# A change to a kernel

A Trainium2 kernel in raw Bass. Each change is traced through the code before it is run; then its result is given, and at the end why.

## The inputs

The reference program's inputs, by name, type and shape:

~~~text
L0_attn_a_x: float32 [16, 256, 128]
L0_attn_a_Wq: float32 [128, 128]
L0_attn_a_bq: float32 [128]
L0_attn_a_Wk: float32 [128, 128]
L0_attn_a_bk: float32 [128]
L0_attn_a_Wv: float32 [128, 128]
L0_attn_a_bv: float32 [128]
L0_attn_a_Wp: float32 [128, 128]
L0_attn_a_bp: float32 [128]
L0_attn_b_Wq: float32 [128, 128]
L0_attn_b_bq: float32 [128]
L0_attn_b_Wk: float32 [128, 128]
L0_attn_b_bk: float32 [128]
L0_attn_b_Wv: float32 [128, 128]
L0_attn_b_bv: float32 [128]
L0_attn_b_Wo: float32 [128, 128]
L0_attn_b_bo: float32 [128]
L0_attn_b_rel_emb: float32 [257, 8]
L0_ffn_gate_weight: float32 [8, 128]
L0_ffn_w1: float32 [8, 512, 128]
L0_ffn_b1: float32 [8, 512]
L0_ffn_w2: float32 [8, 128, 512]
L0_ffn_b2: float32 [8, 128]
~~~

## The kernel

This version passes the check below. Parts that the changes do not touch are left out, as marked.

~~~python
from contextlib import ExitStack
import concourse.bass as bass
from concourse import mybir
F32 = mybir.dt.float32
F16 = mybir.dt.float16
I32 = mybir.dt.int32
ALU = mybir.AluOpType
ACT = mybir.ActivationFunctionType
AX = mybir.AxisListType
P = 128
B, T, D = 16, 256, 128
NT = B * T
TILES = NT // P
HEADS, DH = 16, 8
G = 4
SLOTS = HEADS // G
KH = T // P
NB = 2
PAIRS = B // NB
GT = NB * T
QH = T // 2
QCOLS = NB * HEADS * QH
EXPERTS, HID = 8, 512
HC = HID // P
BLOCKS = NT // 512
GATED = 4 * 128 * 6
EPS = 1e-5
REL = 2 * T - 1
REL_MAX = 128
MROW = 24
MSCALE = 256.0
SCALE = float(DH) ** -0.5
ONE = 2
BLK = 10
# ... lines 35 to 49 left out
        self.stats = sem("stats")
        self.col = sem("col")
        self.sqrt = sem("sqrt")
        self.rstd = sem("rstd")
        self.cols = sem("cols")
# ... lines 55 to 57 left out
        self.high = sem("high")
        self.low = sem("low")
        self.logit = sem("logit")
        self.logit_out = sem("logit_out")
class Attention:
    def __init__(self, sem):
        self.bias = sem("bias")
# ... lines 65 to 68 left out
        self.qm = sem("qm")
# ... lines 70 to 81 left out
        self.s2 = sem("s2")
        self.exp = sem("exp")
        self.pv = sem("pv")
# ... lines 85 to 91 left out
        self.x_new = sem("x_new")
# ... lines 93 to 96 left out
        self.step = sem("step")
# ... lines 98 to 100 left out
        self.raw = sem("raw")
        self.w_high = sem("w_high")
# ... lines 103 to 108 left out
        self.high = sem("high")
# ... lines 110 to 113 left out
        self.low = sem("low")
        self.begun = [self.gelu, self.gated, self.b2_used, self.mm2, self.low]
def network(nc, x, wa, wb, bias_a, bias_b, bv_a, bv_b, bp_a, bp_b, rel, masks, ident, gate, w1, b1, w2, b2, out):
    with ExitStack() as ctx:
        def sb(name, shape, dt):
            return ctx.enter_context(nc.sbuf_tensor(name, shape, dt))
        xs = sb("xs", [P, NT], F32)
        xh = sb("xh", [P, NT], F16)
        xl = sb("xl", [P, NT], F16)
        stats = sb("stats", [P, TILES, 6], F32)
        lnv = sb("lnv", [P, 8, TILES], F32)
        ident32 = sb("ident32", [P, P], F32)
# ... lines 126 to 138 left out
        gth = sb("gth", [P, EXPERTS], F16)
        gtl = sb("gtl", [P, EXPERTS], F16)
# ... lines 141 to 144 left out
        w1h, w1l, w2h, w2l = (share[:, 4096 * n:4096 * n + 4096] for n in range(4))
        qm = [share[:, 8192 * n:8192 * n + 8192] for n in range(2)]
        ks = [sb(f"ks{n}", [P, SLOTS * GT], F16) for n in range(2)]
        qs = sb("qs", [P, SLOTS * GT], F16)
# ... lines 149 to 160 left out
        lg = sb("lg", [P, TILES * EXPERTS], F32)
# ... lines 162 to 165 left out
        big = sb("big", [P, 32768], F16)
        raw1 = big[:, 0:8192].bitcast(F32)
        raw2 = big[:, 8192:16384].bitcast(F32)
# ... lines 169 to 179 left out
        hl2 = big[:, 16384:20480]
        gst = big[:, 20480:20544].bitcast(F32)
        gtt = big[0:EXPERTS, 20544:21568].bitcast(F32)
        xn = big[:, 28672:30720].bitcast(F32).rearrange("p (a b) -> p a b", a=2)
        zt = big[:, 31232:31744].bitcast(F32)
        junk = [big[:, 31744 + 256 * n:32000 + 256 * n] for n in range(3)]
        ps = ctx.enter_context(nc.psum_tensor("ps", [P, 8, 512], F32))
        def region(u):
            return ps[:, 2 + u % 3, :]
        def sem(phase):
            return lambda name: ctx.enter_context(nc.semaphore(f"{phase}_{name}"))
        su = Setup(sem("setup"))
        LN = [LayerNorm(sem(f"ln{n}")) for n in range(4)]
        AT = [Attention(sem(f"attn{n}")) for n in "ab"]
        TH = [Threshold(sem(f"thr{n}")) for n in range(2)]
        FF = [Experts(sem(f"ffn{n}")) for n in range(2)]
        out_done = ctx.enter_context(nc.semaphore("out_done"))
# ... lines 197 to 199 left out
        def since(eng, sem, n):
            if not isinstance(n, int) or n > 0:
                eng.wait_ge(sem, n)
# ... lines 203 to 232 left out
        QUERIES = range(4)
        KEYS_VALUES = range(4, 10)
        def beside(p, qh, projections, rel_on):
            t, pn = 2 * p + qh + 1, p + 1 + qh
            return [("relative", k, t) for k in range(16)] * rel_on + [("first", k, t) for k in range(16)] \
                + [("project", k, pn) for k in projections[:2]] + [("maxima", 0, t)] \
                + [("project", k, pn) for k in projections[2:]]
        def before(rel_on):
            return [("project", k, 0) for k in range(10)] + beside(0, -1, [], rel_on) + [("project", k, 1) for k in QUERIES]
        def portion(v, part, items, projections):
            early, late = len(projections[:2]), len(projections[2:])
            n = len(items) - early - late - 1
            if v < 6:
                c = 2 * v + part
                return range(n * c // 12, n * (c + 1) // 12 + (early + 1 if c == 11 else 0))
            n += early + 1
            return range(n + late * (v - 6) // 2, n + late * (v - 5) // 2) if part else []
        def bank(n):
            return ps[:, (0, 1, 5)[n % 3], :]
        def pe_setup(pe):
            pe.wait_ge(su.consts, 176)
            pe.wait_ge(su.weights, 48)
            for k in range(2 * BLK):
                raw = rawa if k < BLK else rawb
                if k == 0:
                    pe.wait_ge(su.binar, 1)
                if k >= 2:
                    pe.wait_ge(su.evac, k - 1)
                kk = k % BLK
                nc.tensor.transpose(ps[:, k % 2, 0:P], raw[:, kk * P:kk * P + P], ident32[:]).then_inc(su.tr, 1)
        def groups(first, rest):
            return [(first, 0), (first, 1)], [(rest, 0), (first, 2), (rest, 1), (first, 3)], [(rest, 6), (rest, 7)]
        def pe_ln(pe, s, logits):
            def transposes(n, j):
                pe.wait_ge(s.normed, n + 1)
                pe.wait_ge(s.normed2, n + 1)
                since(pe, s.low, n - 1)
                for t in range(4):
                    m = nc.tensor.transpose(ps[:, j, t * P:t * P + P], xn[:, j, t * P:t * P + P], ident32[:])
                m.then_inc(s.tr, 1)
            def scores(n, j):
                if not logits:
                    return
                pe.wait_ge(s.low, n + 1)
                for t in range(4):
                    c = (n * 4 + t) * P
                    o = ps[:, 2, bass.ds((n * 4 + t) * EXPERTS, EXPERTS)]
                    nc.tensor.matmul(o, xh[:, bass.ds(c, P)], gth[:], start=True, stop=False)
                    nc.tensor.matmul(o, xh[:, bass.ds(c, P)], gtl[:], start=False, stop=False)
                    m = nc.tensor.matmul(o, xl[:, bass.ds(c, P)], gth[:], start=False, stop=True)
                m.then_inc(s.logit, 1)
            begin, loop, end = groups(transposes, scores)
            for stage, n in begin:
                stage(n, n % 2)
            with pe.Fori(0, 3) as i:
                for stage, n in loop:
                    stage(2 * i + n, n % 2)
            for stage, n in end:
                stage(n, n % 2)
        def pe_attn(pe, a):
            s = AT[a]
            rel_on = a == 1
# ... lines 295 to 354 left out
            def work(items, n, p, par, qh):
                if n >= 3:
                    left(*items[n - 3])
                kind, k, x = items[n]
                if kind == "project":
                    prep(bank(n), k, x)
                elif kind == "relative":
                    relative(bank(n), k, p, par, qh)
                elif kind == "first":
                    first_pass(bank(n), k, p, par, qh)
                else:
                    max_transpose(bank(n), x)
            def second_pass(v, t, par, qh):
                b, slot = v // 4, v % 4
                if v == 0:
                    pe.wait_ge(s.m_row, 16 * (t + 1))
                    if rel_on:
                        pe.wait_ge(s.e_low, 16 * (t + 1))
                for kh in range(KH):
                    u = KH * v + kh
                    if u == 0:
                        since(pe, s.exp, 16 * t)
                    elif u >= 3:
                        pe.wait_ge(s.exp, 16 * t + u - 2)
                    scores(region(u), b, slot, kh, par, qh, True).then_inc(s.s2, 1)
            def pv(v, t, p, par):
                b, slot = v // 4, v % 4
                pe.wait_ge(s.exp, 16 * t + 2 * v + 2)
                if slot == 0:
                    since(pe, s.o_copy, 2 * t + b)
                    pe.wait_ge(s.v_out, 4 * (p + 1))
                for kh in range(KH):
                    for g in range(G):
                        v0 = ((b * KH + kh) * HEADS + slot * G + g) * 32
                        m = nc.tensor.matmul(ps[32 * g:32 * g + 32, 6, slot * QH:slot * QH + QH], vp[par][:, v0:v0 + 32],
                                             pt[:, v % 4, (kh * G + g) * QH:(kh * G + g + 1) * QH], start=kh == 0,
                                             stop=kh == KH - 1, tile_position=(0, 32 * g))
                m.then_inc(s.pv, 1)
            def out_transpose(n):
                pe.wait_ge(s.o_copy, n + 1)
                since(pe, s.x_new, n)
                for slot in range(SLOTS):
                    m = nc.tensor.transpose(ps[:, 7, slot * QH:slot * QH + QH], osb[:, slot * QH:slot * QH + QH],
                                            ident32[:])
                m.then_inc(s.ot, 1)
            def back_transpose(n):
                pe.wait_ge(s.a, n + 1)
                nc.tensor.transpose(ps[:, 7, 0:P], asb[:], ident32[:]).then_inc(s.at, 1)
            def project(n):
                pe.wait_ge(s.at_copy, n + 1)
                nc.tensor.matmul(ps[:, 7, 0:P], ats[:], wpt[a][:], start=True, stop=True).then_inc(s.pp, 1)
            def step(p, par, qh, projections, first=False, ahead=True):
                t = 2 * p + qh
                pn, parn, qn = (p, par, 1) if qh == 0 else (p + 1, 1 - par, 0)
                items = beside(p, qh, projections, rel_on)
                for v in range(8):
                    second_pass(v, t, par, qh)
                    if v == 0 and ahead:
                        if qh == 0:
                            pe.wait_ge(s.evac, 8 * PAIRS if isinstance(p, int) and p == PAIRS - 1 else 8 * p + 12)
                        else:
                            pe.wait_ge(s.v_out, 4 * (p + 2))
                    for part in range(2):
                        if part == 0 and not first:
                            if v == 0:
                                pv(7, t - 1, p if qh else p - 1, par if qh else 1 - par)
                            if v == 1:
                                out_transpose(2 * t - 1)
                            if v == 2:
                                back_transpose(2 * t - 1)
                            if v == 3:
                                project(2 * t - 1)
                        if part == 0 and v == 5:
                            out_transpose(2 * t)
                        if part == 1 and v:
                            pv(v - 1, t, p, par)
                        if part == 1 and v == 6:
                            back_transpose(2 * t)
                        if part == 1 and v == 7:
                            project(2 * t)
                        for n in portion(v, part, items, projections) if ahead else []:
                            work(items, n, pn, parn, qn)
            pe.wait_ge(LN[2 * a].low, 8)
            items = before(rel_on)
            for n in range(len(items)):
                work(items, n, 0, 0, 0)
            step(0, 0, 0, KEYS_VALUES, first=True)
            with pe.Fori(0, PAIRS // 2 - 1) as i:
                for par in range(2):
                    step(2 * i + par, par, 1, QUERIES)
                    step(2 * i + par + 1, 1 - par, 0, KEYS_VALUES)
            last = PAIRS - 2
            step(last, 0, 1, [])
            step(last + 1, 1, 0, [])
            step(last + 1, 1, 1, [], ahead=False)
            t = 2 * PAIRS - 1
            pv(7, t, last + 1, 1)
            out_transpose(2 * t + 1)
            back_transpose(2 * t + 1)
            project(2 * t + 1)
        def pe_threshold(pe, s):
            pe.wait_ge(s.cnt, 1)
            nc.tensor.matmul(ps[:, 6, 0:1], ones16[:], cnt[:, 0:1], start=True, stop=True).then_inc(s.tot, 1)
            with pe.Fori(0, 15) as i:
                pe.wait_ge(s.cnt, 3 * i + 4)
                nc.tensor.matmul(ps[:, 6, 0:3], ones16[:], cnt[:], start=True, stop=True).then_inc(s.tot, 1)
            pe.wait_ge(s.cnt, 47)
            nc.tensor.matmul(ps[:, 6, 0:1], ones16[:], cnt[:, 0:1], start=True, stop=True).then_inc(s.tot, 1)
# ... lines 463 to 514 left out
        def _(pe):
            pe_setup(pe)
            pe.wait_ge(su.evac, 2 * BLK)
            pe.wait_ge(su.split, 1)
            pe_ln(pe, LN[0], False)
            pe_attn(pe, 0)
            pe_ln(pe, LN[1], True)
            pe_threshold(pe, TH[0])
            pe_ffn(pe, FF[0], LN[1])
            pe_ln(pe, LN[2], False)
            pe_attn(pe, 1)
            pe_ln(pe, LN[3], True)
            pe_threshold(pe, TH[1])
            pe_ffn(pe, FF[1], LN[3])
        def act_ln(act, s):
            def normalise(n, j):
                since(act, s.tr, n - 1)
                for t in range(2, 4):
                    k = n * 4 + t
                    m = nc.scalar.activation(xn[:, j, t * P:t * P + P], xs[:, bass.ds(k * P, P)], ACT.Identity,
                                             bias=lnv[:, 3, bass.ds(k, 1)], scale=lnv[:, 7, bass.ds(k, 1)])
                m.then_inc(s.normed2, 1)
            def high(n, j):
                act.wait_ge(s.tr, n + 1)
                nc.scalar.activation(xh[:, bass.ds(n * 512, 512)], ps[:, j, :], ACT.Copy).then_inc(s.high, 1)
            act.wait_ge(s.col, 1)
            nc.scalar.activation(lnv[:, 3, :], lnv[:, 2, :], ACT.Sqrt).then_inc(s.sqrt, 1)
            act.wait_ge(s.cols, 1)
            begin, loop, end = groups(normalise, high)
            for stage, n in begin:
                stage(n, n % 2)
            with act.Fori(0, 3) as i:
                for stage, n in loop:
                    stage(2 * i + n, n % 2)
            for stage, n in end:
                stage(n, n % 2)
        def act_attn(act, a):
            s = AT[a]
            rel_on = a == 1
            def evacuate(o, k, p):
                act.wait_ge(s.proj, 8 * p + k + 1)
                since(act, s.split, 8 * p + k - 3)
                nc.scalar.activation(x32[:, k % 4, :], o, ACT.Identity, bias=qkb[a][:, k:k + 1])\
                  .then_inc(s.evac, 1)
# ... lines 559 to 567 left out
            def work(items, n, qh):
                kind, k, x = items[n]
                if kind == "project" and k < 8:
                    evacuate(bank(n), k, x)
                elif kind == "relative":
                    relative_high(bank(n), k, x, qh)
# ... lines 574 to 580 left out
            def out_copy(n):
                act.wait_ge(s.pv, 4 * (n + 1))
                since(act, s.ot, n)
                nc.scalar.activation(osb[:], ps[:, 6, :], ACT.Copy).then_inc(s.o_copy, 1)
            def back_copy(n):
                act.wait_ge(s.at, n + 1)
                nc.scalar.activation(ats[:], ps[:, 7, 0:P], ACT.Copy).then_inc(s.at_copy, 1)
            def step(p, par, qh, projections, first=False, ahead=True):
                t = 2 * p + qh
                items = beside(p, qh, projections, rel_on)
                for v in range(8):
                    exponential(v, t)
                    if not first:
                        if v == 0:
                            out_copy(2 * t - 1)
                        if v == 2:
                            back_copy(2 * t - 1)
                    for part in range(2):
                        if part == 1 and v == 4:
                            out_copy(2 * t)
                        if part == 1 and v == 6:
                            back_copy(2 * t)
                        for n in portion(v, part, items, projections) if ahead else []:
                            work(items, n, 1 - qh)
            items = before(rel_on)
            for n in range(len(items)):
                work(items, n, 0)
            step(0, 0, 0, KEYS_VALUES, first=True)
            with act.Fori(0, PAIRS // 2 - 1) as i:
                for par in range(2):
                    step(2 * i + par, par, 1, QUERIES)
                    step(2 * i + par + 1, 1 - par, 0, KEYS_VALUES)
            last = PAIRS - 2
            step(last, 0, 1, [])
            step(last + 1, 1, 0, [])
            step(last + 1, 1, 1, [], ahead=False)
            out_copy(4 * PAIRS - 1)
            back_copy(4 * PAIRS - 1)
        def act_ffn(act, s):
            def gelu(i, e):
                for c in range(HC):
                    n = HC * (EXPERTS * i + e) + c
                    act.wait_ge(s.mm1, n + 1)
                    since(act, s.low, ONE + n - HC + 1)
                    nc.scalar.activation(h32[:, c * 512:c * 512 + 512], ps[:, c, :], ACT.Gelu_apprx_tanh,
                                         bias=b1s[:, e * HC + c:e * HC + c + 1]).then_inc(s.gelu, 1)
            gelu(0, 0)
            with act.Fori(0, BLOCKS - 1) as i:
                for e in range(1, EXPERTS + 1):
                    gelu(i + e // EXPERTS, e % EXPERTS)
            for e in range(1, EXPERTS):
                gelu(BLOCKS - 1, e)
        @block.scalar
        def _(act):
            act.wait_ge(su.weights, 48)
            act.wait_ge(su.ones, 5)
            nc.scalar.activation(sg, rawa, ACT.Sign).then_inc(su.sign, 1)
            for n in range(4):
                act_ln(act, LN[n])
                if n % 2:
                    act.wait_ge(FF[n // 2].raw, 32)
                    act.wait_ge(AT[n // 2].s2, 32 * PAIRS)
                    nc.scalar.activation(w1h, raw1, ACT.Copy).then_inc(FF[n // 2].w_high, 1)
                    nc.scalar.activation(w2h, raw2, ACT.Copy).then_inc(FF[n // 2].w_high, 1)
                if n % 2 == 0:
                    act_attn(act, n // 2)
                else:
                    act_ffn(act, FF[n // 2])
        def dve_setup(v):
            nc.vector.memset(vp[0][:], 0.0).then_inc(su.ones, 1)
            nc.vector.memset(vp[1][:], 0.0).then_inc(su.ones, 1)
            nc.vector.memset(ones16[:], 1.0).then_inc(su.ones, 1)
            v.wait_ge(su.ones, 3)
            for n in range(2):
                nc.vector.memset(vp[n][:].rearrange("p (n c) -> p n c", c=32)[:, :, 8:9], 1.0).then_inc(su.ones, 1)
            v.wait_ge(su.weights, 48)
            v.wait_ge(su.consts, 176)
            nc.vector.tensor_copy(ident16[:], ident32[:]).then_inc(su.alpha, 1)
            nc.vector.tensor_reduce(alpha[:], rawa.rearrange("p (n c) -> p n c", c=P), AX.X, ALU.add,
                                    apply_absolute_value=True).then_inc(su.alpha, 1)
            v.wait_ge(su.alpha, 2)
            nc.vector.tensor_scalar(alpha[:], alpha[:], 1.0 / D, None, ALU.mult).then_inc(su.alpha, 1)
            v.wait_ge(su.sign, 1)
            v.wait_ge(su.alpha, 3)
            nc.vector.tensor_tensor(sg, sg, rawa, ALU.subtract).then_inc(su.alpha, 1)
            v.wait_ge(su.alpha, 4)
            nc.vector.tensor_tensor(rawa, rawa, sg, ALU.add).then_inc(su.alpha, 1)
            v.wait_ge(su.alpha, 5)
            blocks = rawa.rearrange("p (n c) -> p n c", c=P)
            nc.vector.tensor_tensor(blocks, blocks, alpha[:].unsqueeze(2).broadcast_to([P, BLK, P]), ALU.mult)\
              .then_inc(su.binar, 1)
            for k in range(2 * BLK):
                a, kk = k // BLK, k % BLK
                v.wait_ge(su.tr, k + 1)
                src = ps[:, k % 2, 0:P]
                if kk < 9:
                    w = slice(kk * P, kk * P + P)
                    nc.vector.tensor_copy(wth[a][:, w], src).then_inc(su.alpha, 1)
                    v.wait_ge(su.alpha, 6 + 9 * a + kk)
                    nc.vector.tensor_tensor(wtl[a][:, w], src, wth[a][:, w], ALU.subtract).then_inc(su.evac, 1)
                else:
                    nc.vector.tensor_copy(wpt[a][:], src).then_inc(su.evac, 1)
            n = 5 + 18
            for hi, lo, raw in ((gth, gtl, gt32[:]),):
                nc.vector.tensor_copy(hi[:], raw).then_inc(su.alpha, 1)
                n += 1
                v.wait_ge(su.alpha, n)
                nc.vector.tensor_tensor(lo[:], raw, hi[:], ALU.subtract).then_inc(su.alpha, 1)
                n += 1
            nc.vector.tensor_copy(tmp16[:, 0:REL], rawr).then_inc(su.alpha, 1)
            n += 1
            v.wait_ge(su.alpha, n)
            nc.vector.scalar_tensor_tensor(out=relh[:], in0=tmp16[:, 0:REL], scalar=mask[:, 1:2], in1=rawr,
                                           op0=ALU.mult, op1=ALU.add).then_inc(su.split, 1)
        def statistics(k, s):
            nc.vector.bn_stats(stats[:, bass.ds(k, 1), :].rearrange("p a b -> p (a b)"), xs[:, bass.ds(k * P, P)])\
              .then_inc(s.stats, 1)
        def dve_ln(v, s, logits):
            v.wait_ge(s.stats, TILES)
            n = [0]
            def link(m):
                n[0] += 1
                m.then_inc(s.rstd, 1)
                v.wait_ge(s.rstd, n[0])
            me, ve, mo, vo = (stats[:, :, k] for k in (1, 2, 4, 5))
            c = [lnv[:, k, :] for k in range(8)]
            link(nc.vector.tensor_tensor(c[0], me, mo, ALU.add))
            link(nc.vector.tensor_tensor(c[1], me, mo, ALU.subtract))
            link(nc.vector.tensor_tensor(c[4], ve, vo, ALU.add))
            link(nc.vector.tensor_scalar(c[0], c[0], 0.5, None, ALU.mult))
            link(nc.vector.tensor_tensor(c[1], c[1], c[1], ALU.mult))
            link(nc.vector.tensor_scalar(c[4], c[4], 1.0 / D, EPS, ALU.mult, ALU.add))
            nc.vector.scalar_tensor_tensor(out=c[2], in0=c[1], scalar=0.25, in1=c[4], op0=ALU.mult, op1=ALU.add)\
              .then_inc(s.col, 1)
            v.wait_ge(s.sqrt, 1)
            link(nc.vector.reciprocal(c[5], c[3]))
            v.wait_ge(s.col, 1)
            link(nc.vector.tensor_tensor(c[6], c[5], c[5], ALU.mult))
            link(nc.vector.tensor_tensor(c[6], c[6], c[2], ALU.mult))
            link(nc.vector.tensor_scalar(c[6], c[6], -0.5, 1.5, ALU.mult, ALU.add))
            link(nc.vector.tensor_tensor(c[7], c[6], c[5], ALU.mult))
            nc.vector.scalar_tensor_tensor(out=c[3], in0=c[0], scalar=-1.0, in1=c[7], op0=ALU.mult, op1=ALU.mult)\
              .then_inc(s.cols, 1)
            def normalise(n, j):
                since(v, s.tr, n - 1)
                for t in range(2):
                    k = n * 4 + t
                    m = nc.vector.tensor_scalar(xn[:, j, t * P:t * P + P], xs[:, bass.ds(k * P, P)],
                                                lnv[:, 0, bass.ds(k, 1)], lnv[:, 7, bass.ds(k, 1)],
                                                ALU.subtract, ALU.mult)
                m.then_inc(s.normed, 1)
            def low(n, j):
                v.wait_ge(s.high, n + 1)
                nc.vector.tensor_tensor(xl[:, bass.ds(n * 512, 512)], ps[:, j, :], xh[:, bass.ds(n * 512, 512)],
                                        ALU.subtract).then_inc(s.low, 1)
            begin, loop, end = groups(normalise, low)
            for stage, n in begin:
                stage(n, n % 2)
            with v.Fori(0, 3) as i:
                for stage, n in loop:
                    stage(2 * i + n, n % 2)
            for stage, n in end:
                stage(n, n % 2)
            if logits:
                v.wait_ge(s.logit, 8)
                nc.vector.tensor_copy(lg[:], ps[:, 2, 0:TILES * EXPERTS]).then_inc(s.logit_out, 1)
        def dve_attn(v, a):
            s = AT[a]
            rel_on = a == 1
# ... lines 750 to 794 left out
            def work(items, n, par, qh):
                kind, k, x = items[n]
                if kind == "project":
                    prep(bank(n), k, x, par)
                elif kind == "relative":
                    relative_low(bank(n), k, x, qh)
                elif kind == "first":
                    reduce(bank(n), k, x)
                else:
                    maxima(bank(n), x)
            def normalise(n):
                v.wait_ge(s.ot, n + 1)
                o = ps[:, 7, :].rearrange("p (h c) -> p h c", c=32)
                nc.vector.reciprocal(rden[:].unsqueeze(2), o[:, :, DH:DH + 1]).then_inc(s.rden, 1)
                v.wait_ge(s.rden, n + 1)
                nc.vector.tensor_tensor(asb[:].rearrange("p (h c) -> p h c", c=DH), o[:, :, 0:DH],
                                        rden[:].unsqueeze(2).broadcast_to([P, HEADS, DH]), ALU.mult).then_inc(s.a, 1)
            def residual(n, tile):
                v.wait_ge(s.pp, n + 1)
                xc = xs[:, bass.ds(tile * P, P)]
                nc.vector.tensor_tensor(xc, xc, ps[:, 7, 0:P], ALU.add).then_inc(s.x_new, 1)
            def after(n, tile):
                v.wait_ge(s.x_new, n + 1)
                statistics(tile, LN[2 * a + 1])
            def step(p, par, qh, projections, first=False, ahead=True):
                t = 2 * p + qh
                items = beside(p, qh, projections, rel_on)
                for c in range(8):
                    if not first:
                        if c == 1:
                            normalise(2 * t - 1)
                        if c == 3:
                            residual(2 * t - 1, 4 * (p if qh else p - 1) + 2 + (1 - qh))
                        if c in (1, 4):
                            after(2 * t - 2 + c // 4, 4 * (p if qh else p - 1) + c // 2 + (1 - qh))
                    if c == 5:
                        normalise(2 * t)
                    for part in range(2):
                        for n in portion(c, part, items, projections) if ahead else []:
                            work(items, n, par if qh else 1 - par, 1 - qh)
                    if c == 7:
                        residual(2 * t, 4 * p + qh)
            items = before(rel_on)
            for n in range(len(items)):
                work(items, n, items[n][2], 0)
            v.wait_ge(s.bias, 4)
            step(0, 0, 0, KEYS_VALUES, first=True)
            with v.Fori(0, PAIRS // 2 - 1) as i:
                for par in range(2):
                    step(2 * i + par, par, 1, QUERIES)
                    step(2 * i + par + 1, 1 - par, 0, KEYS_VALUES)
            last = PAIRS - 2
            step(last, 0, 1, [])
            step(last + 1, 1, 0, [])
            step(last + 1, 1, 1, [], ahead=False)
            normalise(4 * PAIRS - 1)
            residual(4 * PAIRS - 1, 4 * PAIRS - 1)
            after(4 * PAIRS - 2, 4 * PAIRS - 3)
            after(4 * PAIRS - 1, 4 * PAIRS - 1)
        def dve_threshold(v, s):
            n = [0]
            def link(m):
                n[0] += 1
                m.then_inc(s.step, 1)
                v.wait_ge(s.step, n[0])
# ... lines 860 to 905 left out
        def dve_ffn(v, s, ln):
            def split(i, e):
                n = EXPERTS * i + e
                hi, lo = ((hh, hl), (hh2, hl2))[e % 2]
                v.wait_ge(s.mm2, ONE + n - 1)
                for c in range(HC):
                    v.wait_ge(s.high, HC * n + c + 1)
                    w = slice(c * 512, c * 512 + 512)
                    nc.vector.tensor_tensor(lo[:, w], h32[:, w], hi[:, w], ALU.subtract).then_inc(s.low, 1)
            def gated(i, e):
                v.wait_ge(s.mm2, ONE + EXPERTS * i + e + 1)
                v.wait_ge(s.gated, ONE + EXPERTS * i + e)
                if e == 0:
                    v.wait_ge(s.gst, i + 1)
                if e == 3:
                    v.wait_ge(s.b2_used, ONE + i + 1)
                for t in range(4):
                    xc = xs[:, bass.ds(i * 512 + t * P, P)]
                    m = nc.vector.scalar_tensor_tensor(out=xc, in0=ps[:, 4 + e % 2, t * P:t * P + P],
                                                       scalar=gst[:, t * EXPERTS + e:t * EXPERTS + e + 1], in1=xc,
                                                       op0=ALU.mult, op1=ALU.add)
                m.then_inc(s.gated, 1)
                if e == EXPERTS - 1 and ln:
                    v.wait_ge(s.gated, ONE + EXPERTS * (i + 1))
                    for t in range(4):
                        statistics(4 * i + t, ln)
            def tokens(i, last):
                v.wait_ge(s.gated, ONE + EXPERTS * i)
                nc.vector.tensor_copy(gst, lg[:, bass.ds(i * 32, 32)]).then_inc(s.gst, 1)
                for e in range(1, EXPERTS + 1 - last):
                    split(i + e // EXPERTS, e % EXPERTS)
                    if e == 2:
                        v.wait_ge(s.gT, i + 1)
                        nc.vector.tensor_copy(gtt, ps[0:EXPERTS, 6, :]).then_inc(s.gTs, 1)
                    gated(i, e - 1)
                    if e == 3:
                        v.wait_ge(s.b2, i + 1)
                        v.wait_ge(s.gated, ONE + EXPERTS * i + 3)
                        xc = xs[:, bass.ds(i * 512, 512)]
                        nc.vector.tensor_tensor(xc, xc, ps[:, 7, :], ALU.add).then_inc(s.b2_used, 1)
            split(0, 0)
            with v.Fori(0, BLOCKS - 1) as i:
                tokens(i, False)
            tokens(BLOCKS - 1, True)
            gated(BLOCKS - 1, EXPERTS - 1)
        @block.vector
        def _(v):
            dve_setup(v)
            v.wait_ge(su.x, 64)
            with v.Fori(0, 4) as i:
                for k in range(8):
                    statistics(i * 8 + k, LN[0])
            dve_ln(v, LN[0], False)
            dve_attn(v, 0)
            v.wait_ge(AT[0].x_new, TILES)
            dve_ln(v, LN[1], True)
            v.wait_ge(LN[1].logit_out, 1)
            dve_threshold(v, TH[0])
            dve_ffn(v, FF[0], LN[2])
            v.wait_ge(FF[0].gated, ONE + BLOCKS * EXPERTS)
            dve_ln(v, LN[2], False)
            dve_attn(v, 1)
            v.wait_ge(AT[1].x_new, TILES)
            dve_ln(v, LN[3], True)
            v.wait_ge(LN[3].logit_out, 1)
            dve_threshold(v, TH[1])
            dve_ffn(v, FF[1], None)
# ... lines 973 to 1025 left out
def kernel(**inputs):
# ... lines 1027 to 1048 left out
    rel = np.tile(np.concatenate([rel, rel, rel, np.zeros_like(rel)], axis=0), (G, 1))
    arrays = {
# ... lines 1051 to 1053 left out
        "bv_a": np.tile(g["L0_attn_a_bv"][None, :], (P, 1)), "bv_b": np.tile(g["L0_attn_b_bv"][None, :], (P, 1)),
        "bp_a": np.tile(g["L0_attn_a_bp"][None, :], (P, 1)), "bp_b": np.tile(g["L0_attn_b_bo"][None, :], (P, 1)),
# ... lines 1056 to 1064 left out
    for name in list(arrays):
        arrays[name] = np.ascontiguousarray(arrays[name])
        args.append(nc.dram_tensor(name, arrays[name].shape, F32, kind="ExternalInput").ap())
    args.append(nc.dram_tensor("out", (P, NT), F32, kind="ExternalOutput").ap())
# ... lines 1069 to 1073 left out
~~~

## The check

Each version is built for the chip and then run in the instruction-level simulator with its race detector on. The run must end, and the outputs must be finite and agree with the reference within bounds. A version can fail by a data race, a semaphore race, a deadlock, NaN or inf, wrong values, a read of memory that it has not written, or a refusal by the build. The simulator fills memory that was never written with NaN and refuses most reads of bytes that still belong to an earlier tile. The race detector takes semaphore waits and drains, with what follows from them, as order. Queue order serves between TensorE's matmuls and transposes, except in the row-tile case below; on another engine it does not order a compute instruction's write after an earlier compute instruction's read, whatever the distance. It also counts as data races, when nothing orders them, two engines on one PSUM bank and 32-partition quadrant, reads included; two matmuls from different row tiles of one tiling mode into one bank and quadrant; and two Pool instructions in which different Q7 cores both read or both write the same 16 partitions, the cores being counted from each operand's start partition. A wait on an engine's compute instruction covers its earlier compute instructions. Most reads of SBUF or PSUM bytes last written under another tensor's name are refused, padding included.

## Change 1, to the kernel above

~~~diff
--- before.py
+++ after.py
@@ -180,9 +180,9 @@
         hl2 = big[:, 16384:20480]
         gst = big[:, 20480:20544].bitcast(F32)
         gtt = big[0:EXPERTS, 20544:21568].bitcast(F32)
-        xn = big[:, 28672:30720].bitcast(F32).rearrange("p (a b) -> p a b", a=2)
         zt = big[:, 31232:31744].bitcast(F32)
         junk = [big[:, 31744 + 256 * n:32000 + 256 * n] for n in range(3)]
+        xn = [m.bitcast(F32).rearrange("p (a b) -> p a b", a=2) for m in (big[:, 28672:30720], qs[:])]
         ps = ctx.enter_context(nc.psum_tensor("ps", [P, 8, 512], F32))
         def region(u):
             return ps[:, 2 + u % 3, :]
@@ -249,6 +249,26 @@
             return range(n + late * (v - 6) // 2, n + late * (v - 5) // 2) if part else []
         def bank(n):
             return ps[:, (0, 1, 5)[n % 3], :]
+        def opening(work, count, first, rest):
+            first(0)
+            first(1)
+            for n in (0, 1):
+                rest(n)
+                first(n + 2)
+            for n in range(count):
+                work(n)
+                if 4 <= n < 10:
+                    rest(n - 2)
+                    if n < 8:
+                        first(n)
+        def closing(v, first, rest):
+            if v == 0:
+                first(0)
+                first(1)
+            else:
+                rest(v - 1)
+                if v < 6:
+                    first(v + 1)
         def pe_setup(pe):
             pe.wait_ge(su.consts, 176)
             pe.wait_ge(su.weights, 48)
@@ -260,35 +280,29 @@
                     pe.wait_ge(su.evac, k - 1)
                 kk = k % BLK
                 nc.tensor.transpose(ps[:, k % 2, 0:P], raw[:, kk * P:kk * P + P], ident32[:]).then_inc(su.tr, 1)
-        def groups(first, rest):
-            return [(first, 0), (first, 1)], [(rest, 0), (first, 2), (rest, 1), (first, 3)], [(rest, 6), (rest, 7)]
-        def pe_ln(pe, s, logits):
-            def transposes(n, j):
+        def pe_ln(pe, s, after):
+            banks = (0, 1) if after else (6, 7)
+            def transposes(n):
+                j = n % 2
                 pe.wait_ge(s.normed, n + 1)
                 pe.wait_ge(s.normed2, n + 1)
                 since(pe, s.low, n - 1)
                 for t in range(4):
-                    m = nc.tensor.transpose(ps[:, j, t * P:t * P + P], xn[:, j, t * P:t * P + P], ident32[:])
+                    m = nc.tensor.transpose(ps[:, banks[j], t * P:t * P + P], xn[after][:, j, t * P:t * P + P],
+                                            ident32[:])
                 m.then_inc(s.tr, 1)
-            def scores(n, j):
-                if not logits:
+            def logits(n):
+                if not after:
                     return
                 pe.wait_ge(s.low, n + 1)
                 for t in range(4):
-                    c = (n * 4 + t) * P
-                    o = ps[:, 2, bass.ds((n * 4 + t) * EXPERTS, EXPERTS)]
-                    nc.tensor.matmul(o, xh[:, bass.ds(c, P)], gth[:], start=True, stop=False)
-                    nc.tensor.matmul(o, xh[:, bass.ds(c, P)], gtl[:], start=False, stop=False)
-                    m = nc.tensor.matmul(o, xl[:, bass.ds(c, P)], gth[:], start=False, stop=True)
+                    k = n * 4 + t
+                    o = ps[:, 5, k * EXPERTS:(k + 1) * EXPERTS]
+                    nc.tensor.matmul(o, xh[:, k * P:k * P + P], gth[:], start=True, stop=False)
+                    nc.tensor.matmul(o, xh[:, k * P:k * P + P], gtl[:], start=False, stop=False)
+                    m = nc.tensor.matmul(o, xl[:, k * P:k * P + P], gth[:], start=False, stop=True)
                 m.then_inc(s.logit, 1)
-            begin, loop, end = groups(transposes, scores)
-            for stage, n in begin:
-                stage(n, n % 2)
-            with pe.Fori(0, 3) as i:
-                for stage, n in loop:
-                    stage(2 * i + n, n % 2)
-            for stage, n in end:
-                stage(n, n % 2)
+            return transposes, logits
         def pe_attn(pe, a):
             s = AT[a]
             rel_on = a == 1
@@ -403,13 +417,13 @@
             def project(n):
                 pe.wait_ge(s.at_copy, n + 1)
                 nc.tensor.matmul(ps[:, 7, 0:P], ats[:], wpt[a][:], start=True, stop=True).then_inc(s.pp, 1)
-            def step(p, par, qh, projections, first=False, ahead=True):
+            def step(p, par, qh, projections, first=False, last=False):
                 t = 2 * p + qh
                 pn, parn, qn = (p, par, 1) if qh == 0 else (p + 1, 1 - par, 0)
                 items = beside(p, qh, projections, rel_on)
                 for v in range(8):
                     second_pass(v, t, par, qh)
-                    if v == 0 and ahead:
+                    if v == 0 and not last:
                         if qh == 0:
                             pe.wait_ge(s.evac, 8 * PAIRS if isinstance(p, int) and p == PAIRS - 1 else 8 * p + 12)
                         else:
@@ -432,26 +446,34 @@
                             back_transpose(2 * t)
                         if part == 1 and v == 7:
                             project(2 * t)
-                        for n in portion(v, part, items, projections) if ahead else []:
+                        for n in portion(v, part, items, projections) if not last else []:
                             work(items, n, pn, parn, qn)
-            pe.wait_ge(LN[2 * a].low, 8)
+                    if last:
+                        closing(v, *next_ln)
             items = before(rel_on)
-            for n in range(len(items)):
+            def begin(n):
+                if n == 0:
+                    pe.wait_ge(LN[2 * a].low, 1)
+                if items[n] == ("project", 0, 1):
+                    pe.wait_ge(LN[2 * a].low, 8)
                 work(items, n, 0, 0, 0)
+            next_ln = pe_ln(pe, LN[2 * a + 1], 1)
+            opening(begin, len(items), *pe_ln(pe, LN[2 * a], 0))
             step(0, 0, 0, KEYS_VALUES, first=True)
             with pe.Fori(0, PAIRS // 2 - 1) as i:
                 for par in range(2):
                     step(2 * i + par, par, 1, QUERIES)
                     step(2 * i + par + 1, 1 - par, 0, KEYS_VALUES)
-            last = PAIRS - 2
-            step(last, 0, 1, [])
-            step(last + 1, 1, 0, [])
-            step(last + 1, 1, 1, [], ahead=False)
+            step(PAIRS - 2, 0, 1, [])
+            step(PAIRS - 1, 1, 0, [])
+            step(PAIRS - 1, 1, 1, [], last=True)
             t = 2 * PAIRS - 1
-            pv(7, t, last + 1, 1)
+            pv(7, t, PAIRS - 1, 1)
             out_transpose(2 * t + 1)
             back_transpose(2 * t + 1)
             project(2 * t + 1)
+            for stage in next_ln:
+                stage(7)
         def pe_threshold(pe, s):
             pe.wait_ge(s.cnt, 1)
             nc.tensor.matmul(ps[:, 6, 0:1], ones16[:], cnt[:, 0:1], start=True, stop=True).then_inc(s.tot, 1)
@@ -516,38 +538,29 @@
             pe_setup(pe)
             pe.wait_ge(su.evac, 2 * BLK)
             pe.wait_ge(su.split, 1)
-            pe_ln(pe, LN[0], False)
             pe_attn(pe, 0)
-            pe_ln(pe, LN[1], True)
             pe_threshold(pe, TH[0])
             pe_ffn(pe, FF[0], LN[1])
-            pe_ln(pe, LN[2], False)
             pe_attn(pe, 1)
-            pe_ln(pe, LN[3], True)
             pe_threshold(pe, TH[1])
             pe_ffn(pe, FF[1], LN[3])
-        def act_ln(act, s):
-            def normalise(n, j):
+        def act_columns(act, s, k, tiles):
+            act.wait_ge(s.col, k + 1)
+            nc.scalar.activation(lnv[:, 3, tiles], lnv[:, 2, tiles], ACT.Sqrt).then_inc(s.sqrt, 1)
+            act.wait_ge(s.cols, k + 1)
+        def act_ln(act, s, after):
+            banks = (0, 1) if after else (6, 7)
+            def normalise(n):
                 since(act, s.tr, n - 1)
                 for t in range(2, 4):
                     k = n * 4 + t
-                    m = nc.scalar.activation(xn[:, j, t * P:t * P + P], xs[:, bass.ds(k * P, P)], ACT.Identity,
-                                             bias=lnv[:, 3, bass.ds(k, 1)], scale=lnv[:, 7, bass.ds(k, 1)])
+                    m = nc.scalar.activation(xn[after][:, n % 2, t * P:t * P + P], xs[:, k * P:k * P + P], ACT.Identity,
+                                             bias=lnv[:, 3, k:k + 1], scale=lnv[:, 7, k:k + 1])
                 m.then_inc(s.normed2, 1)
-            def high(n, j):
+            def high(n):
                 act.wait_ge(s.tr, n + 1)
-                nc.scalar.activation(xh[:, bass.ds(n * 512, 512)], ps[:, j, :], ACT.Copy).then_inc(s.high, 1)
-            act.wait_ge(s.col, 1)
-            nc.scalar.activation(lnv[:, 3, :], lnv[:, 2, :], ACT.Sqrt).then_inc(s.sqrt, 1)
-            act.wait_ge(s.cols, 1)
-            begin, loop, end = groups(normalise, high)
-            for stage, n in begin:
-                stage(n, n % 2)
-            with act.Fori(0, 3) as i:
-                for stage, n in loop:
-                    stage(2 * i + n, n % 2)
-            for stage, n in end:
-                stage(n, n % 2)
+                nc.scalar.activation(xh[:, n * 512:n * 512 + 512], ps[:, banks[n % 2], :], ACT.Copy).then_inc(s.high, 1)
+            return normalise, high
         def act_attn(act, a):
             s = AT[a]
             rel_on = a == 1
@@ -585,7 +598,7 @@
             def back_copy(n):
                 act.wait_ge(s.at, n + 1)
                 nc.scalar.activation(ats[:], ps[:, 7, 0:P], ACT.Copy).then_inc(s.at_copy, 1)
-            def step(p, par, qh, projections, first=False, ahead=True):
+            def step(p, par, qh, projections, first=False, last=False):
                 t = 2 * p + qh
                 items = beside(p, qh, projections, rel_on)
                 for v in range(8):
@@ -600,22 +613,29 @@
                             out_copy(2 * t)
                         if part == 1 and v == 6:
                             back_copy(2 * t)
-                        for n in portion(v, part, items, projections) if ahead else []:
+                        for n in portion(v, part, items, projections) if not last else []:
                             work(items, n, 1 - qh)
+                    if last:
+                        if v == 0:
+                            act_columns(act, LN[2 * a + 1], 0, slice(0, TILES - 4))
+                        closing(v, *next_ln)
             items = before(rel_on)
-            for n in range(len(items)):
-                work(items, n, 0)
+            next_ln = act_ln(act, LN[2 * a + 1], 1)
+            act_columns(act, LN[2 * a], 0, slice(0, TILES))
+            opening(lambda n: work(items, n, 0), len(items), *act_ln(act, LN[2 * a], 0))
             step(0, 0, 0, KEYS_VALUES, first=True)
             with act.Fori(0, PAIRS // 2 - 1) as i:
                 for par in range(2):
                     step(2 * i + par, par, 1, QUERIES)
                     step(2 * i + par + 1, 1 - par, 0, KEYS_VALUES)
-            last = PAIRS - 2
-            step(last, 0, 1, [])
-            step(last + 1, 1, 0, [])
-            step(last + 1, 1, 1, [], ahead=False)
+            step(PAIRS - 2, 0, 1, [])
+            step(PAIRS - 1, 1, 0, [])
+            step(PAIRS - 1, 1, 1, [], last=True)
             out_copy(4 * PAIRS - 1)
             back_copy(4 * PAIRS - 1)
+            act_columns(act, LN[2 * a + 1], 1, slice(TILES - 4, TILES))
+            for stage in next_ln:
+                stage(7)
         def act_ffn(act, s):
             def gelu(i, e):
                 for c in range(HC):
@@ -635,17 +655,13 @@
             act.wait_ge(su.weights, 48)
             act.wait_ge(su.ones, 5)
             nc.scalar.activation(sg, rawa, ACT.Sign).then_inc(su.sign, 1)
-            for n in range(4):
-                act_ln(act, LN[n])
-                if n % 2:
-                    act.wait_ge(FF[n // 2].raw, 32)
-                    act.wait_ge(AT[n // 2].s2, 32 * PAIRS)
-                    nc.scalar.activation(w1h, raw1, ACT.Copy).then_inc(FF[n // 2].w_high, 1)
-                    nc.scalar.activation(w2h, raw2, ACT.Copy).then_inc(FF[n // 2].w_high, 1)
-                if n % 2 == 0:
-                    act_attn(act, n // 2)
-                else:
-                    act_ffn(act, FF[n // 2])
+            for a in range(2):
+                act_attn(act, a)
+                act.wait_ge(FF[a].raw, 32)
+                act.wait_ge(AT[a].s2, 32 * PAIRS)
+                nc.scalar.activation(w1h, raw1, ACT.Copy).then_inc(FF[a].w_high, 1)
+                nc.scalar.activation(w2h, raw2, ACT.Copy).then_inc(FF[a].w_high, 1)
+                act_ffn(act, FF[a])
         def dve_setup(v):
             nc.vector.memset(vp[0][:], 0.0).then_inc(su.ones, 1)
             nc.vector.memset(vp[1][:], 0.0).then_inc(su.ones, 1)
@@ -653,6 +669,10 @@
             v.wait_ge(su.ones, 3)
             for n in range(2):
                 nc.vector.memset(vp[n][:].rearrange("p (n c) -> p n c", c=32)[:, :, 8:9], 1.0).then_inc(su.ones, 1)
+            for n in range(4):
+                v.wait_ge(su.x, 16 * (n + 1))
+                for k in range(8):
+                    statistics(8 * n + k, LN[0])
             v.wait_ge(su.weights, 48)
             v.wait_ge(su.consts, 176)
             nc.vector.tensor_copy(ident16[:], ident32[:]).then_inc(su.alpha, 1)
@@ -695,15 +715,15 @@
         def statistics(k, s):
             nc.vector.bn_stats(stats[:, bass.ds(k, 1), :].rearrange("p a b -> p (a b)"), xs[:, bass.ds(k * P, P)])\
               .then_inc(s.stats, 1)
-        def dve_ln(v, s, logits):
-            v.wait_ge(s.stats, TILES)
-            n = [0]
+        def dve_columns(v, s, k, tiles):
+            v.wait_ge(s.stats, tiles.stop)
+            n = [11 * k]
             def link(m):
                 n[0] += 1
                 m.then_inc(s.rstd, 1)
                 v.wait_ge(s.rstd, n[0])
-            me, ve, mo, vo = (stats[:, :, k] for k in (1, 2, 4, 5))
-            c = [lnv[:, k, :] for k in range(8)]
+            me, ve, mo, vo = (stats[:, tiles, j] for j in (1, 2, 4, 5))
+            c = [lnv[:, j, tiles] for j in range(8)]
             link(nc.vector.tensor_tensor(c[0], me, mo, ALU.add))
             link(nc.vector.tensor_tensor(c[1], me, mo, ALU.subtract))
             link(nc.vector.tensor_tensor(c[4], ve, vo, ALU.add))
@@ -712,38 +732,29 @@
             link(nc.vector.tensor_scalar(c[4], c[4], 1.0 / D, EPS, ALU.mult, ALU.add))
             nc.vector.scalar_tensor_tensor(out=c[2], in0=c[1], scalar=0.25, in1=c[4], op0=ALU.mult, op1=ALU.add)\
               .then_inc(s.col, 1)
-            v.wait_ge(s.sqrt, 1)
+            v.wait_ge(s.sqrt, k + 1)
             link(nc.vector.reciprocal(c[5], c[3]))
-            v.wait_ge(s.col, 1)
+            v.wait_ge(s.col, k + 1)
             link(nc.vector.tensor_tensor(c[6], c[5], c[5], ALU.mult))
             link(nc.vector.tensor_tensor(c[6], c[6], c[2], ALU.mult))
             link(nc.vector.tensor_scalar(c[6], c[6], -0.5, 1.5, ALU.mult, ALU.add))
             link(nc.vector.tensor_tensor(c[7], c[6], c[5], ALU.mult))
             nc.vector.scalar_tensor_tensor(out=c[3], in0=c[0], scalar=-1.0, in1=c[7], op0=ALU.mult, op1=ALU.mult)\
               .then_inc(s.cols, 1)
-            def normalise(n, j):
+        def dve_ln(v, s, after):
+            banks = (0, 1) if after else (6, 7)
+            def normalise(n):
                 since(v, s.tr, n - 1)
                 for t in range(2):
                     k = n * 4 + t
-                    m = nc.vector.tensor_scalar(xn[:, j, t * P:t * P + P], xs[:, bass.ds(k * P, P)],
-                                                lnv[:, 0, bass.ds(k, 1)], lnv[:, 7, bass.ds(k, 1)],
-                                                ALU.subtract, ALU.mult)
+                    m = nc.vector.tensor_scalar(xn[after][:, n % 2, t * P:t * P + P], xs[:, k * P:k * P + P],
+                                                lnv[:, 0, k:k + 1], lnv[:, 7, k:k + 1], ALU.subtract, ALU.mult)
                 m.then_inc(s.normed, 1)
-            def low(n, j):
+            def low(n):
                 v.wait_ge(s.high, n + 1)
-                nc.vector.tensor_tensor(xl[:, bass.ds(n * 512, 512)], ps[:, j, :], xh[:, bass.ds(n * 512, 512)],
-                                        ALU.subtract).then_inc(s.low, 1)
-            begin, loop, end = groups(normalise, low)
-            for stage, n in begin:
-                stage(n, n % 2)
-            with v.Fori(0, 3) as i:
-                for stage, n in loop:
-                    stage(2 * i + n, n % 2)
-            for stage, n in end:
-                stage(n, n % 2)
-            if logits:
-                v.wait_ge(s.logit, 8)
-                nc.vector.tensor_copy(lg[:], ps[:, 2, 0:TILES * EXPERTS]).then_inc(s.logit_out, 1)
+                nc.vector.tensor_tensor(xl[:, n * 512:n * 512 + 512], ps[:, banks[n % 2], :],
+                                        xh[:, n * 512:n * 512 + 512], ALU.subtract).then_inc(s.low, 1)
+            return normalise, low
         def dve_attn(v, a):
             s = AT[a]
             rel_on = a == 1
@@ -816,7 +827,7 @@
             def after(n, tile):
                 v.wait_ge(s.x_new, n + 1)
                 statistics(tile, LN[2 * a + 1])
-            def step(p, par, qh, projections, first=False, ahead=True):
+            def step(p, par, qh, projections, first=False, last=False):
                 t = 2 * p + qh
                 items = beside(p, qh, projections, rel_on)
                 for c in range(8):
@@ -830,27 +841,37 @@
                     if c == 5:
                         normalise(2 * t)
                     for part in range(2):
-                        for n in portion(c, part, items, projections) if ahead else []:
+                        for n in portion(c, part, items, projections) if not last else []:
                             work(items, n, par if qh else 1 - par, 1 - qh)
+                    if last:
+                        if c == 0:
+                            v.wait_ge(s.qm, 8 * PAIRS)
+                            dve_columns(v, LN[2 * a + 1], 0, slice(0, TILES - 4))
+                        closing(c, *next_ln)
                     if c == 7:
                         residual(2 * t, 4 * p + qh)
             items = before(rel_on)
-            for n in range(len(items)):
-                work(items, n, items[n][2], 0)
+            next_ln = dve_ln(v, LN[2 * a + 1], 1)
+            dve_columns(v, LN[2 * a], 0, slice(0, TILES))
+            opening(lambda n: work(items, n, items[n][2], 0), len(items), *dve_ln(v, LN[2 * a], 0))
             v.wait_ge(s.bias, 4)
             step(0, 0, 0, KEYS_VALUES, first=True)
             with v.Fori(0, PAIRS // 2 - 1) as i:
                 for par in range(2):
                     step(2 * i + par, par, 1, QUERIES)
                     step(2 * i + par + 1, 1 - par, 0, KEYS_VALUES)
-            last = PAIRS - 2
-            step(last, 0, 1, [])
-            step(last + 1, 1, 0, [])
-            step(last + 1, 1, 1, [], ahead=False)
+            step(PAIRS - 2, 0, 1, [])
+            step(PAIRS - 1, 1, 0, [])
+            step(PAIRS - 1, 1, 1, [], last=True)
             normalise(4 * PAIRS - 1)
             residual(4 * PAIRS - 1, 4 * PAIRS - 1)
             after(4 * PAIRS - 2, 4 * PAIRS - 3)
             after(4 * PAIRS - 1, 4 * PAIRS - 1)
+            dve_columns(v, LN[2 * a + 1], 1, slice(TILES - 4, TILES))
+            for stage in next_ln:
+                stage(7)
+            v.wait_ge(LN[2 * a + 1].logit, 8)
+            nc.vector.tensor_copy(lg[:], ps[:, 5, 0:TILES * EXPERTS]).then_inc(LN[2 * a + 1].logit_out, 1)
         def dve_threshold(v, s):
             n = [0]
             def link(m):
@@ -951,22 +972,12 @@
         @block.vector
         def _(v):
             dve_setup(v)
-            v.wait_ge(su.x, 64)
-            with v.Fori(0, 4) as i:
-                for k in range(8):
-                    statistics(i * 8 + k, LN[0])
-            dve_ln(v, LN[0], False)
             dve_attn(v, 0)
-            v.wait_ge(AT[0].x_new, TILES)
-            dve_ln(v, LN[1], True)
             v.wait_ge(LN[1].logit_out, 1)
             dve_threshold(v, TH[0])
             dve_ffn(v, FF[0], LN[2])
             v.wait_ge(FF[0].gated, ONE + BLOCKS * EXPERTS)
-            dve_ln(v, LN[2], False)
             dve_attn(v, 1)
-            v.wait_ge(AT[1].x_new, TILES)
-            dve_ln(v, LN[3], True)
             v.wait_ge(LN[3].logit_out, 1)
             dve_threshold(v, TH[1])
             dve_ffn(v, FF[1], None)
~~~

### Trace

**1. Hunks, in order.**
- `xn` becomes two buffers: `big[:, 28672:30720]`, and `qs[:]` viewed as F32 `[P, 2, 512]`.
- `opening` and `closing` are added; they interleave the LayerNorm stages with attention.
- `pe_ln`, `act_ln`, `dve_ln` return two stages. Banks are (6, 7) before attention and (0, 1) after it; logits move from bank 2 to 5.
- In `pe_attn`, `low` is awaited at 1 and then 8, and the last step calls `closing`.
- ACT and DVE column work for the LayerNorm after attention is split into tiles 0–27 and 28–31, over `stats`, `col`, `sqrt`, `cols`, `rstd`.
- `dve_setup` computes LN[0] statistics after `su.x` reaches 16, 32, 48, 64; the single wait for 64 goes.
- The block bodies drop the separate LayerNorm calls and the `x_new` waits at `TILES`.

**2. Shape and owner of `xn[1]`.** `qs` holds `SLOTS * GT` = 4·512 = 2048 F16, which is 1024 F32, hence `[P, 2, 512]`. The transpose reads bytes written through the same tensor name. Could a mask step still be reading the queries? DVE runs `v.wait_ge(s.qm, 8 * PAIRS)`, 64, before the columns. ACT starts only after `cols`, which DVE posts later. Eight `qm` increments per pair fits four groups by two halves, but the incrementing lines are left out. On that reading the reuse is ordered.

**3. Opening, by hand.** DVE and ACT do normalise 0 and 1. PE transposes them into banks 6 and 7. Stage 2 reuses buffer 0 after `tr` ≥ 1, and PE rewrites bank 6 after `low` ≥ 1. High precedes low through `s.high`, so the two readers do not meet. Work items 0–9 use banks 0, 1, 5. At n = 4 each engine does work(4), rest(2), first(4); at n = 7, rest(5), first(7); at n = 9, rest(7). All eight stages are met. PE's first(4) needs `low` 3, which needs `high` 3 and `tr` 3; stage 2 was transposed before the items began. No cycle appears in the printed waits. The bodies of `left` and `prep` are left out.

**4. Are projections fed in time?** Pair 0 reads columns 0–511, covered by `low` ≥ 1 in `begin(0)`. The first pair-1 item is `("project", 0, 1)`, where PE waits for `low` 8, so later pairs are covered. Bank 6 is next written by `pv(0)`, and bank 7 later; both follow that wait on PE, which covers DVE's low(7) and ACT's high(7).

**5. Closing: tiles and statistics.** At t = 15 the earlier steps have called `after` for n = 0..27. Step t = 14 handled tiles 25 and 27, so tiles 0–27 are complete and `stats` is 28, equal to `tiles.stop`. Stages 0–6 use precisely those. The remaining calls add tiles 28, 30, 29, 31, reaching 32 for the second set. Each set has six links before Sqrt and five after it, so `n = [11 * k]` is right. The residual writes still to come touch tiles 30, 29, 31; tile 28 was written in step 14. The dropped `x_new` wait is replaced by `after(4 * PAIRS - 1, ...)`, which waits for 32.

**6. Closing: cycles and banks.** At v = 0 PE issues pv(7, 14) before first(0), so ACT's out_copy(29), needing `pv` 120, passes and reaches the Sqrt. At v = 4, pv(3) gives 124 before PE's closing. At v = 5 out_transpose(30) finds `x_new` 30 from c = 3. At v = 7 project(30) precedes logits(6), and DVE does low(6) before residual(30). First(7) and rest(7) follow at the end. No cycle. Banks 0 and 1 had ACT and DVE readers; `normed` and `normed2` cover both. Bank 5 logits wait on `low`, then DVE copies after `logit` 8. `xh` writes follow `tr`, which follows PE's projections.

**7. `lnv` and `stats` reuse.** The new columns write what ACT and DVE normalise read for the previous LayerNorm. DVE's low(7) waited for `high` 8, hence `tr` 8, hence `normed` and `normed2` 8. The reads are ordered.

**8. LN[0] input waits.** The new lines are `v.wait_ge(su.x, 16 * (n + 1))`, then eight `statistics(8 * n + k, LN[0])`, each reading 128 columns of `xs`. Trip n = 0 reads columns 0–1023 at count 16; n = 1 reads 1024–2047 at 32; n = 3 reads the last quarter at 64. The old code consumed nothing before 64. That total is four loads of 16 on one semaphore, like 48 for `weights` and 176 for `consts`.

Does 16 identify the first load? Only if each later load is issued after the earlier one completed. The Trainium skill's DMA page says that transfers through one queue do not complete in order, and that a wait for an intermediate multiple can be met by increments of a later transfer. The issuing lines are left out, so chaining is not excluded, but nothing printed provides it and the old consumer needed only the total. With four loads in flight, the waits at 16, 32 and 48 can be met by different increments. The first `bn_stats` then reads columns that another load's count released.

**9. Does anything close it?** `act_columns` and `dve_columns` wait for all 32 statistics, but after the reads. The final wait for 64 orders only the last quarter. The `weights` and `consts` waits come later and concern other loads.

**10. Weighing.** The attention overlap, including `qs` reused as `xn[1]`, closes on `s.qm` and `cols`. The partial waits on `su.x` do not close on a printed line, and are met at the very start. The ambiguous wait is the primary fault; a data race on `xs` is its consequence. The forecast is a semaphore race, with the unseen issue order of the four loads as the main doubt.

Verdict before the run: it fails with a semaphore race (chance of passing: 27 in 100).

### Result

The version failed with a semaphore race.

~~~text
SemaphoreRace: DVE (I-12238) waits for semaphore $100 setup_x >= 16, which can be met by SP (I-52) (incremented it to 16) and also by SP (I-55) (incremented it to 64): on hardware the wait may pass after either.
~~~

## Trying a fix

Step 8 found it: DVE's wait for setup_x >= 16 can be met by SP I-52 or by SP I-55, the one seen reaching 64. Every partial wait of `16 * (n + 1)` has this slip. One wait for 64, before any `bn_stats`, names the whole set of loads.

~~~diff
--- before.py
+++ after.py
@@ -670,6 +670,6 @@
             for n in range(2):
                 nc.vector.memset(vp[n][:].rearrange("p (n c) -> p n c", c=32)[:, :, 8:9], 1.0).then_inc(su.ones, 1)
+            v.wait_ge(su.x, 64)
             for n in range(4):
-                v.wait_ge(su.x, 16 * (n + 1))
                 for k in range(8):
                     statistics(8 * n + k, LN[0])
~~~

At 64 every increment of the four loads is counted, so no other load can meet the wait and all of `xs` has landed before the first `bn_stats`. The statistics stay early in `dve_setup`. A deadlock would need an `xs` load that waits for later DVE setup work, which the near numbers I-52 and I-55 make unlikely. The larger risk is a fault in the attention overlap, never reached before, whose helpers are partly left out. Chance of passing: 76 in 100.

The patched version passed the check.

The run confirms that a wait for the full 64 removes the reported race and that the rest of change 1 passes with it; the patched version was not run on a chip. It cures the fault and keeps the statistics early in `dve_setup`. It gives up overlapping the first statistics with the later `xs` loads. That no load waits for later DVE work was a guess at left-out lines; the run shows no deadlock.

## Why change 1 failed

The deciding rule is in the Trainium skill's DMA page. A DMA's 16 increments come from up to 16 engines that finish independently, so two DMAs in flight on one semaphore can fill each other's count.

The unchanged kernel waited once, `v.wait_ge(su.x, 64)`, before any statistics.

A chip could be harmed: `bn_stats` could read `xs` columns not yet loaded. The page records stale partitions on trn2 from this pattern, in another program.

The trace in hindsight. Step 8 decided it, with step 9 excluding later waits.

Recounted: eight tiles of 128 columns make 1024 per trip; six plus five links give 11; tiles 0–27 give 28 statistics.

Step 8 had to leave open whether the left-out loads were chained. The message settles that the wait for 16 does not identify one load. The data race on `xs` was inferred and is not printed.

Steps 2, 3 and 4 rested on left-out lines (`qm` increments, `left`, `prep`). The patched version keeps all that overlap, and the check found nothing there.

To carry over. When one wait for the full total of several loads on a shared semaphore is split into waits at intermediate multiples of 16, check for each partial wait that every load which it does not count is issued only after that wait, or after the loads which it counts have completed, or else has its own semaphore; issue order on one queue does not make the partial counts identify a load.
